# Adaptive-layer-norm attention followed by six local-attention feed-forward layers

A Trainium2 kernel in raw Bass, and a series of changes to it. Each change is traced through the code, then its result is given.

A first block runs a layer norm, attention and a residual over `x1`. A second layer norm, in four chunks of 512 columns (`ln_xc`, `ln_sq`, `ln_r`), then feeds `modulate`, which writes eight sequences of 256 columns each into `h0`, 257 columns apart. Six layers of eight sequences follow as 48 slots: the tensor engine multiplies into PSUM banks, the vector, scalar and GpSimd engines do the elementwise work, and the sync engine loads weights and moves values. Many buffers are views of one `arena` tile and reuse each other's bytes in successive phases. Hand-written semaphore counts alone order the engines; most waits carry an offset of `CREDIT`, and feed-forward work trails attention by `LAG` slots.

## The inputs

The reference program's inputs, by name, type and shape:

~~~text
L0_attn_emb: float32 [8, 256, 128]
L0_attn_W1: float32 [128, 128]
L0_attn_W2: float32 [128, 128]
L0_attn_W3: float32 [128, 128]
L0_attn_Wo: float32 [128, 128]
L0_ffn_Wqkv: float32 [6, 128, 3072]
L0_ffn_q_scale: float32 [6, 64]
L0_ffn_k_scale: float32 [6, 64]
L0_ffn_Wo: float32 [6, 1024, 128]
L0_ffn_ln_g: float32 [6, 128]
L0_ffn_ln_b: float32 [6, 128]
L0_ffn_W1: float32 [6, 128, 682]
L0_ffn_b1: float32 [6, 682]
L0_ffn_W2: float32 [6, 341, 128]
L0_ffn_b2: float32 [6, 128]
L0_c: float32 [8, 128]
L0_wmod: float32 [128, 768]
~~~

## The kernel

This version passes the check below. Parts that the changes do not touch are left out, as marked.

~~~python
from contextlib import ExitStack
import concourse.bass as bass
from concourse import mybir
ACT = mybir.ActivationFunctionType
ALU = mybir.AluOpType
AX = mybir.AxisListType
F32 = mybir.dt.float32
BF16 = mybir.dt.bfloat16
F32R = mybir.dt.float32r
P = 128
B, N, E = 8, 256, 128
T = B * N
DEPTH = 6
AH, AD = 8, 16
AG = E // AD
AW = 32
AT = N // AH
H, D = 16, 64
INNER = H * D
W = 32
SPAN = 64
U = N // P
HC = H // 2
VD = D + 1
ON = 66
VW = (H // 2) * (D + 1) + 8
HID = 341
HT = [(0, 128), (128, 128), (256, HID - 256)]
SLOTS = DEPTH * B
LAG = 3
CH = 512
NC = T // CH
HP = N + 1
NEG = -1e30
CREDIT = 8
LAST_BANKS = {SLOTS - 3: (7, 6, 1), SLOTS - 2: (4, 5, 2), SLOTS - 1: (7, 6, 1)}
C_ID, C_MEAN, C_SUM2, C_MASK = 0, 128, 256, 384
C_ROPE = C_MASK + 2 * SPAN
C_ROPE1 = C_ROPE + U * 4 * D
C_END = C_ROPE1 + AG * AT
L_G, L_B, L_B2, L_BA, L_BG, L_END = 0, 1, 2, 4, 7, 10
def build(nc, xT, w1s, w2s, w3T, woT, cT, wmod, wqkv, scales, wo, params, w1, w2, consts, out):
    with ExitStack() as ctx:
        def sb(name, shape, dt=F32):
            return ctx.enter_context(nc.sbuf_tensor(name, shape, dt))
        def sem(name):
            return ctx.enter_context(nc.semaphore(name))
# ... lines 48 to 78 left out
        rden = sb("rden", [P, H])
        f_a1 = sb("f_a1", [P, 2, CH])
        f_a2 = sb("f_a2", [P, CH])
        f_a3 = sb("f_a3", [P, NC, CH])
        f_x, f_c = f_a1[:, 0, 0:N], f_a1[:, 0, N:2 * N]
        f_y, f_r = f_a1[:, 1, 0:N], f_a1[:, 1, N:2 * N]
# ... lines 85 to 89 left out
        arena = sb("arena", [P, 14 * 1024])
        def take(at, *shape):
            n = 1
            for s in shape:
                n *= s
            assert at + n <= 14 * 1024
            v = arena[:, at:at + n]
            if len(shape) == 2:
                v = v.rearrange("p (a b) -> p a b", a=shape[0])
            elif len(shape) == 3:
                v = v.rearrange("p (a b c) -> p a b c", a=shape[0], b=shape[1])
            return v
        t_cos = take(0, U, 2, INNER)
        t_sin = take(4096, 2, INNER)
        sq = take(6144, 2, INNER)
        q_t = take(8192, H // 2, P)
        s_sb = take(9216, 2, HC, SPAN)
        p_t = take(10240, H // 2, P)
        o_n = take(11264, INNER)
        o_t = take(12288, H // 2, N)
        ln_xc = take(2048, NC, CH)
        ln_sq = take(4096, NC, CH)
        ln_r = take(6144, NC, CH)
        a_h = take(0, T)
        a_q = take(2048, AG, T // 4)
        a_k = take(6144, AG, T // 4)
        a_w1 = take(11264, AG, 2 * AD)
        a_w2 = take(11520, AG, 2 * AD)
        a_w3 = take(11776, E)
        a_wo = take(11904, E)
        a_cT = take(12032, B)
        a_sil = take(12040, B)
        a_wm = take(12288, 6 * E)
        a_v = (v_sb[:, :, :, :].rearrange("p u w c -> p (u w c)")[:, 0:4 * 2 * AH * 2 * AW]
               .rearrange("p (j i k d) -> p j i k d", j=4, i=2 * AH, k=2))
        a_qs = f_a1[:, 0, :].rearrange("p (k c t) -> p k c t", k=2, c=2)
        a_ks = f_a1[:, 1, :].rearrange("p (k t) -> p k t", k=2)
        a_vs = f_a2[:, :].rearrange("p (k j h d) -> p k j h d", k=2, j=4, h=2)
        a_p = take(0, 8, N)
        a_pts = [h[:, 0:2048].rearrange("p (a b c) -> p a b c", a=8, b=2) for h in (h1, h0)]
        a_of = take(10240, 2, P)
        a_o = f_a3[:, :, :].rearrange("p j (c b h d) -> p j c b h d", c=2, b=2, h=AH)
        a_o_i = f_a3[:, :, :].rearrange("p j (c i d) -> p j c i d", c=2, d=AD)
        a_max = sb("a_max", [P, 8])
        a_nmax = sb("a_nmax", [P, 8])
        a_rden = sb("a_rden", [P, 2, 4])
        ps = ctx.enter_context(nc.psum_tensor("ps", [P, 8, 512], F32))
        def pair_of_banks(g):
            return ps[:, 2 * g:2 * g + 2, :]
# ... lines 139 to 144 left out
        a_negated a_exped
        a_turned a_pt_ready a_pv a_o_copied a_o_turned a_recip a_o_ready a_out_mm x1_ready h0_ready
        f_shifted f_mean f_centred f_squared f_var f_log f_rstd f_normed f_scaled
        f_high f_split w1_high w1_ready
        f_gate_up f_value_up f_gated f_prod f_down f_done
        w_high wq_ready wk_ready wv_ready rope_even rope_odd x_high x_split q_proj k_proj v_proj squared roped
        normed guarded logged inverted rope_added q_scaled k_scaled q_turned k_turned q_copied k_copied v_copied v_moved
# ... lines 152 to 154 left out
        s = {n: sem(n) for n in names}
        x1_c = x1[:, :].rearrange("p (c t) -> p c t", c=NC)
        def ln_mean(pe, c):
            pe.matmul(ps[:, c, :], mean_w, x1_c[:, c, :], start=True, stop=True).then_inc(s["ln_mean"], 1)
        def ln_var(pe, c, k):
            pe.wait_ge(s["ln_squared"], NC * k + c + 1)
            pe.matmul(ps[:, 4 + c, :], mean_w, ln_sq[:, c, :], start=True, stop=True).then_inc(s["ln_var"], 1)
        def ln_centre(dve, c, k):
            dve.wait_ge(s["ln_mean"], NC * k + c + 1)
            dve.tensor_tensor(ln_xc[:, c, :], x1_c[:, c, :], ps[:, c, :], ALU.subtract).then_inc(s["ln_centred"], 1)
        def ln_divide(dve, c, k):
            dve.wait_ge(s["ln_rstd"], NC * k + c + 1)
            dve.wait_ge(s["ln_centred"], NC * k + c + 1)
            dve.tensor_tensor(ln_xc[:, c, :], ln_xc[:, c, :], ln_r[:, c, :], ALU.mult).then_inc(s["ln_normed"], 1)
        def ln_square(act, c, k):
            act.wait_ge(s["ln_centred"], NC * k + c + 1)
            act.activation(ln_sq[:, c, :], ln_xc[:, c, :], ACT.Square).then_inc(s["ln_squared"], 1)
        def ln_inverse(act, c, k):
            act.wait_ge(s["ln_var"], NC * k + c + 1)
            act.activation(ln_r[:, c, :], ps[:, 4 + c, :], ACT.Ln, bias=1e-5).then_inc(s["ln_log"], 1)
            act.wait_ge(s["ln_log"], NC * k + c + 1)
            act.activation(ln_r[:, c, :], ln_r[:, c, :], ACT.Exp, scale=-0.5).then_inc(s["ln_rstd"], 1)
        credited = """
        f_shifted f_mean f_centred f_squared f_var f_log f_rstd f_normed f_scaled
        f_high f_split w1_high w1_ready
        f_gate_up f_value_up f_gated f_prod f_down f_done
        w_high wq_ready wk_ready wv_ready rope_even rope_odd x_high x_split q_proj k_proj v_proj squared roped
        normed guarded logged inverted rope_added q_scaled k_scaled q_turned k_turned q_copied k_copied v_copied v_moved
# ... lines 183 to 186 left out
        def layer_of(f):
            return f >> 3
        def of_sequence(h, f, late=0):
            return h[:, bass.ds((f & (B - 1)) * HP + (1 - late), N)]
        def snap(engine, value):
            return value if isinstance(value, int) else engine.snap(value)
        block = ctx.enter_context(nc.Block())
        @block.sync
        def _(sp):
# ... lines 196 to 204 left out
            sp.dma_start(a_wo, woT).then_inc(s["a_loaded"], 16)
            def load_qkv(layer):
                sp.wait_ge(s["wv_ready"], CREDIT + 16 * layer)
                sp.dma_start(wqkv_sb[:, :], wqkv[layer, :, :]).then_inc(s["w_q_loaded"], 16)
                sp.wait_ge(s["rope_odd"], CREDIT + B * layer)
                sp.dma_start(scl[:, :, :], scales[layer, :, :].unsqueeze(0).to_broadcast([P, 4, D]))\
                  .then_inc(s["w_s_loaded"], 16)
            def load_out(layer):
                sp.wait_ge(s["projected"], CREDIT + B * layer)
                sp.dma_start(wo_sb[:, :, :], wo[layer, :, :].rearrange("(c p) e -> p c e", p=P))\
                  .then_inc(s["w_a_loaded"], 16)
            def load_up(layer):
                sp.wait_ge(s["w1_ready"], CREDIT + B * layer)
                sp.dma_start(w1_sb[:, :], w1[layer, :, :]).then_inc(s["w_1_loaded"], 16)
            def load_norm(layer):
                sp.wait_ge(s["f_scaled"], CREDIT + B * layer)
                sp.dma_start(par[:, L_G:L_B2], params[layer, :, L_G:L_B2]).then_inc(s["p_n_loaded"], 16)
            def load_hidden(layer):
                sp.wait_ge(s["f_prod"], CREDIT + 3 * B * layer)
                sp.dma_start(par[:, L_BA:L_END], params[layer, :, L_BA:L_END]).then_inc(s["p_h_loaded"], 16)
            def load_down(layer):
                sp.wait_ge(s["f_down"], CREDIT + B * layer)
                sp.dma_start(w2_sb[:, 0:2, :], w2[layer, 0:256, :].rearrange("(c p) e -> p c e", p=P))\
                  .then_inc(s["w_2_loaded"], 16)
                sp.dma_start(w2_sb[0:HT[2][1], 2, :], w2[layer, 256:HID, :]).then_inc(s["w_2_loaded"], 16)
                sp.wait_ge(s["f_done"], CREDIT + B * layer)
                sp.dma_start(par[:, L_B2:L_BA], params[layer, :, L_B2:L_BA]).then_inc(s["p_o_loaded"], 16)
            def move_v(pair, m):
                n = 2 * pair + m
                moved = CREDIT + 16 * (18 * pair + 10 * m)
                sp.wait_ge(s["v_copied"], CREDIT + n + 1)
                sp.wait_ge(s["v_moved"], moved)
                sp.wait_ge(s["attended"], CREDIT + 2 * n - 2)
                for w in range(4):
                    for c in range(2):
                        lo, hi = max(W * (w - 1), 0), W * (w + 1)
                        sp.dma_start(v_sb[D * c + SPAN - (hi - lo):D * c + SPAN, m, w, 0:H // 2 * VD],
                                     v_nat[lo:hi, c, :, :].rearrange("p h d -> p (h d)"))\
                          .then_inc(s["v_moved"], 16)
            def carry_v(pair):
                moved, done = CREDIT + 16 * (18 * pair + 8), CREDIT + 4 * pair
                sp.wait_ge(s["v_moved"], moved)
                sp.wait_ge(s["attended"], done)
                for c in range(2):
                    sp.dma_start(v_sb[D * c:D * c + W, 1, 0, 0:H // 2 * VD],
                                 v_sb[D * c + W:D * c + SPAN, 0, 3, 0:H // 2 * VD]).then_inc(s["v_moved"], 16)
            def two_steps(pair):
                move_v(pair, 0)
                carry_v(pair)
                move_v(pair, 1)
            def layer_body(layer, more):
                first = snap(sp, layer * B)
                if more:
                    load_qkv(layer + 1)
                load_up(layer)
                load_out(layer)
                two_steps(snap(sp, first + 1))
                load_norm(layer)
                two_steps(snap(sp, first + 2))
                load_hidden(layer)
                two_steps(snap(sp, first + 3))
                load_down(layer)
                with sp.Fori(LAG, B if more else B - 1) as b:
                    two_steps(sp.snap(first + b + 1))
            load_qkv(0)
            sp.wait_ge(s["zeroed"], 6)
            two_steps(0)
            layer_body(0, True)
            with sp.Fori(1, DEPTH - 1) as layer:
                layer_body(layer, True)
            layer_body(DEPTH - 1, False)
            for first, end in ((0, 2), (2, 4), (4, 6), (6, 7), (7, 8)):
                sp.wait_ge(s["final_done"], end)
                sp.dma_start(out[:, N * first:N * end], x1[:, N * first:N * end]).then_inc(s["stored"], 16)
            sp.wait_ge(s["stored"], 16 * 5)
        @block.gpsimd
        def _(pool):
            pool.memset(v_sb[:, :, :, :], 1.0).then_inc(s["a_zeroed"], 1)
            pool.memset(v_nat[:, :, :, :], 1.0).then_inc(s["zeroed"], 1)
            pool.memset(w1_hi[:, :, :].bitcast(F32), 0.0).then_inc(s["zeroed"], 1)
            pool.memset(w1_lo[:, :, :].bitcast(F32), 0.0).then_inc(s["zeroed"], 1)
            pool.memset(k_t[:, :, :], 0.0).then_inc(s["zeroed"], 1)
            def low(pair, m):
                n = 2 * pair + m
                col = (pair & (B - 1)) * HP + P * m
                pool.wait_ge(s["x_high"], CREDIT + 2 * n + 2)
                pool.tensor_tensor(x_lo[0:64, m, :], h0[0:64, bass.ds(col + 1, P)],
# ... lines 292 to 320 left out
            def split_up(layer):
                pool.wait_ge(s["w1_high"], CREDIT + layer + 1)
                pool.tensor_tensor(w1_lo[:, :, 0:HID], w1_sb[:, :].rearrange("p (k c) -> p k c", k=2),
                                   w1_hi[:, :, 0:HID].bitcast(F32), ALU.subtract).then_inc(s["w1_ready"], B)
# ... lines 325 to 335 left out
            def rest(f):
                pool.wait_ge(s["f_high"], CREDIT + f + 1)
                pool.tensor_tensor(f_lo[:, :], f_y, f_hi[:, :].bitcast(F32), ALU.subtract).then_inc(s["f_split"], 1)
            def slot(g, norm=True, ahead=True, more=True, after=None, layer=None):
                f = g - 2
                if norm:
                    divide(f)
                scale(g, 1)
                if ahead:
                    rotate(g + 1, 0, 0)
                    if after == 7:
                        split_weights(layer, 2)
                    low(g + 1, 1)
                if norm:
                    scale_norm(f)
                if ahead:
                    rotate(g + 1, 0, 1)
                    if after == 6:
                        table(layer, 0)
                    scale(g + 1, 0)
                    if after == 6:
                        split_weights(layer, 0)
                    rotate(g + 1, 1, 0)
                    if after == 6:
                        split_weights(layer, 1)
                    if more:
                        low(g + 2, 0)
                if norm:
                    rest(f)
                if ahead:
                    rotate(g + 1, 1, 1)
                    if after == 6:
                        table(layer, 1)
                    if after == 2:
                        split_up(layer)
# ... lines 371 to 410 left out
            with pool.Fori(SLOTS - 5, SLOTS - 2) as g:
                slot(pool.snap(g))
            slot(SLOTS - 2, more=False)
            slot(SLOTS - 1, ahead=False)
            for f in (SLOTS - 2, SLOTS - 1):
# ... lines 416 to 419 left out
        def _(pe):
            pe.wait_ge(s["mean_loaded"], 16)
            pe.wait_ge(s["x_loaded"], 16)
            for c in range(NC):
                ln_mean(pe, c)
            pe.wait_ge(s["mod_loaded"], 16)
# ... lines 426 to 428 left out
            mm.then_inc(s["mod_mm"], 1)
            for c in range(NC):
                if c == NC - 1:
                    pe.wait_ge(s["mod_ready"], 1)
                ln_var(pe, c, 0)
# ... lines 434 to 440 left out
            for n, w in enumerate((a_w1, a_w2)):
                for g in range(AG):
# ... lines 443 to 445 left out
                    for j in range(4):
                        mm = pe.matmul(ps[32 * j:32 * j + 32, i % 4, :], w[:, g, :],
                                       a_h[:, CH * j:CH * j + CH], start=True, stop=True)
                    mm.then_inc(s["a_proj"], 1)
            for g in range(AG):
# ... lines 451 to 483 left out
            def a_attend(i, k):
                pe.wait_ge(s["a_pt_ready"], CREDIT + 2 * i + 2)
                pe.wait_ge(s["a_v_staged"], i + 1)
                if not (isinstance(i, int) and i == 0):
                    pe.wait_ge(s["a_o_copied"], i)
                for c in range(2):
# ... lines 490 to 495 left out
            def a_turn_o(i):
# ... lines 497 to 500 left out
                mm.then_inc(s["a_o_turned"], 1)
            def a_step(i, k, turn_before=True, attend_before=True, more=True):
                if more:
                    a_scores(i + 1, 1 - k, 0)
                a_turn(i, 0)
                if turn_before:
                    a_turn_o(i - 2)
                if attend_before:
                    a_attend(i - 1, 1 - k)
                if more:
                    a_scores(i + 1, 1 - k, 1)
                a_turn(i, 1)
# ... lines 513 to 519 left out
            a_step(2 * AH - 2, 0)
            a_step(2 * AH - 1, 1, more=False)
            a_turn_o(2 * AH - 2)
            a_attend(2 * AH - 1, 1)
# ... lines 524 to 531 left out
            def x1_mean(c):
                pe.wait_ge(s["x1_ready"], 2 * c + 2)
                ln_mean(pe, c)
# ... lines 535 to 596 left out
            def scores(pair, m, g):
# ... lines 598 to 602 left out
                for w in range(2):
                    first = int(m == 0 and w == 0)
                    for c in range(2):
                        r = slice(D * c, D * c + D)
# ... lines 607 to 657 left out
            def project_out(pair, half):
                if half == 0:
                    pe.wait_ge(s["o_copied"], CREDIT + 2 * pair + 2)
                    pe.wait_ge(s["w_a_loaded"], 16 * layer_of(pair) + 16)
                    pe.wait_ge(s["centred"], CREDIT + 4 * pair + 5 if not isinstance(pair, int) or pair < SLOTS - 1
                               else CREDIT + 4 * pair + 4)
                for c in range(4 * half, 4 * half + 4):
# ... lines 665 to 668 left out
            def mean(f, bank=1):
                pe.wait_ge(s["f_shifted"], CREDIT + 2 * f + 2)
                pe.matmul(ps[:, bank, 0:N], mean_w, f_x, start=True, stop=True).then_inc(s["f_mean"], 1)
            def variance(f):
                pe.wait_ge(s["f_squared"], CREDIT + f + 1)
                pe.wait_ge(s["o_normed"], CREDIT + 4 * f + 8)
                pe.matmul(ps[:, 2, 0:N], mean_w, f_sq, start=True, stop=True).then_inc(s["f_var"], 1)
            def last_variance(f):
                pe.wait_ge(s["f_squared"], CREDIT + f + 1)
                pe.matmul(ps[:, 3, N:2 * N], mean_w, f_sq, start=True, stop=True).then_inc(s["f_var"], 1)
            def up(out, k, i):
                w = slice(P * i, P * i + P)
                pe.matmul(out, w1_lo[:, k, w], f_hi[:, :], start=True, stop=False, skip_group_check=True)
                pe.matmul(out, w1_hi[:, k, w], f_lo[:, :], start=False, stop=False, skip_group_check=True)
                return pe.matmul(out, w1_hi[:, k, w], f_hi[:, :], start=False, stop=True, skip_group_check=True)
            def gates_up(f):
                pe.wait_ge(s["f_split"], CREDIT + f + 1)
                pe.wait_ge(s["w1_ready"], CREDIT + f + 1)
                pe.wait_ge(s["v_copied"], CREDIT + 2 * (f + LAG) + 2)
                up(ps[:, 7, 0:N], 1, 2).then_inc(s["f_gate_up"], 1)
                pe.wait_ge(s["centred"], CREDIT + 4 * (f + LAG) + 1)
                up(ps[:, 1, 0:N], 1, 0)
                up(ps[:, 1, N:2 * N], 1, 1).then_inc(s["f_gate_up"], 1)
            def values_up(f):
                pe.wait_ge(s["f_gated"], CREDIT + 3 * f + 3)
                up(ps[:, 1, 0:N], 0, 0)
                up(ps[:, 1, N:2 * N], 0, 1).then_inc(s["f_value_up"], 1)
                pe.wait_ge(s["att_done"], CREDIT + f + LAG)
                up(ps[:, 0, 0:N], 0, 2).then_inc(s["f_value_up"], 1)
            def last_up(f):
                a, b, c = LAST_BANKS[f]
                pe.wait_ge(s["f_split"], CREDIT + f + 1)
                pe.wait_ge(s["w1_ready"], CREDIT + f + 1)
                up(ps[:, a, 0:N], 1, 2)
                up(ps[:, a, N:2 * N], 0, 2).then_inc(s["f_gate_up"], 1)
                up(ps[:, b, 0:N], 1, 0)
                up(ps[:, b, N:2 * N], 1, 1).then_inc(s["f_gate_up"], 1)
                up(ps[:, c, 0:N], 0, 0)
                up(ps[:, c, N:2 * N], 0, 1).then_inc(s["f_value_up"], 2)
            def down(f, bank=0):
                pe.wait_ge(s["f_prod"], CREDIT + 3 * f + 3)
                pe.wait_ge(s["w_2_loaded"], 32 * layer_of(f) + 32)
                for i in range(3):
                    size = HT[i][1]
                    mm = pe.matmul(ps[:, bank, 0:N], w2_sb[0:size, i, :], f_a[0:size, i, :],
                                   start=(i == 0), stop=(i == 2))
                mm.then_inc(s["f_down"], 1)
            def slot(g, out=True, ff=True, ahead=True):
                scores(g, 0, 0)
                scores(g, 0, 1)
                if ahead:
                    q(g + 1, 0)
                if ff:
                    gates_up(g - LAG)
                if out:
                    project_out(g - 1, 0)
                if ahead:
                    k(g + 1, 0, gates=ff)
                turn_p(g, 0, 0)
                if out:
                    project_out(g - 1, 1)
                turn_p(g, 0, 1)
                if ff:
                    values_up(g - LAG)
                attend(g, 0, 0)
                attend(g, 0, 1, over_q=ahead)
                turn_k(g, 1)
                turn_q(g, 1)
                if ahead:
                    v(g + 1, 0)
                turn_o(g, 0)
                scores(g, 1, 0)
                scores(g, 1, 1)
                if ahead:
                    q(g + 1, 1)
                    k(g + 1, 1)
                turn_p(g, 1, 0)
                if ff:
                    down(g - LAG)
                turn_p(g, 1, 1)
                if out:
                    mean(g - 1)
                attend(g, 1, 0)
                attend(g, 1, 1, over_q=ahead)
                if ahead:
                    turn_k(g + 1, 0)
                    turn_q(g + 1, 0)
                else:
                    pe.wait_ge(s["v_copied"], CREDIT + 2 * SLOTS)
                    pe.wait_ge(s["f_centred"], CREDIT + SLOTS - 1)
                    last_up(SLOTS - 3)
                if out:
                    variance(g - 1)
                if ahead:
                    v(g + 1, 1)
                if out:
                    pe.wait_ge(s["f_log"], CREDIT + g)
                turn_o(g, 1)
            pe.wait_ge(s["zeroed"], 6)
            pe.wait_ge(s["bf_ready"], 2)
            q(0, 0)
            pe.wait_ge(s["ln_log"], 2 * NC)
            k(0, 0)
            v(0, 0)
# ... lines 773 to 798 left out
        def _(act):
            act.preload_act_table_set("natural_log_exp_and_others")
            act.wait_ge(s["c_loaded"], 16)
            act.activation(a_sil, a_cT, ACT.Exp, scale=-1.0).then_inc(s["silu_e"], 1)
            for c in range(NC):
                ln_square(act, c, 0)
            act.wait_ge(s["mod_mm"], 1)
            act.activation(mod[:, :, :].rearrange("p k b -> p (k b)"), ps[:, 7, 0:6 * B], ACT.Copy)\
               .then_inc(s["mod_ready"], 1)
            for c in range(NC):
                ln_inverse(act, c, 0)
            def round_weights(layer, j):
# ... lines 811 to 814 left out
            def round_up(layer):
                act.wait_ge(s["w_1_loaded"], 16 * layer + 16)
                act.wait_ge(s["f_value_up"], CREDIT + 2 * B * layer)
                act.activation(w1_hi[:, :, 0:HID], w1_sb[:, :].rearrange("p (k c) -> p k c", k=2), ACT.Copy)\
                   .then_inc(s["w1_high"], 1)
# ... lines 820 to 846 left out
            def a_step(i, k):
                a_exps(i, 0)
                a_copy_p(i - 1, 1 - k, 1)
                a_exps(i, 1)
                a_copy_p(i, k, 0)
# ... lines 852 to 859 left out
            def high(pair, m):
                n = 2 * pair + m
                col = (pair & (B - 1)) * HP + P * m
                act.wait_ge(s["v_proj"], CREDIT + n - 1)
                act.wait_ge(s["f_done"], CREDIT + pair - (B - 1))
                act.activation(x_hi[0:64, m, :], h0[0:64, bass.ds(col + 1, P)], ACT.Copy).then_inc(s["x_high"], 1)
                act.activation(x_hi[64:128, m, :], h0[64:128, bass.ds(col, P)], ACT.Copy).then_inc(s["x_high"], 1)
            def square_of(pair, m, j):
                n = 2 * pair + m
                act.wait_ge(s["roped"], CREDIT + 4 * n + 2 * j + 2)
                act.wait_ge(s["normed"], CREDIT + 2 * n)
                act.activation(sq[:, j, :], pair_of_banks((1, 3)[j]).rearrange("p a b -> p (a b)"),
                               ACT.Square).then_inc(s["squared"], 1)
            def inverse_norms(pair, m):
                n = 2 * pair + m
                act.wait_ge(s["guarded"], CREDIT + n + 1)
                act.activation(norml[:, :], norm2[:, :], ACT.Ln, scale=2.0 ** 24).then_inc(s["logged"], 1)
                act.wait_ge(s["logged"], CREDIT + n + 1)
                act.wait_ge(s["q_scaled"], CREDIT + n)
                act.wait_ge(s["k_scaled"], CREDIT + n)
                act.activation(rnorm[:, :], norml[:, :], ACT.Exp, scale=-0.5, bias=8.317766166719343)\
                   .then_inc(s["inverted"], 1)
            def copy_q(pair, m):
                n = 2 * pair + m
                act.wait_ge(s["q_turned"], CREDIT + n + 1)
                act.wait_ge(s["scored"], CREDIT + 2 * n)
                act.activation(q_t.rearrange("p c (t k) -> p t c k", t=2),
                               pair_of_banks(2).rearrange("p t (c k) -> p t c k", c=8), ACT.Copy)\
                   .then_inc(s["q_copied"], 1)
            def copy_k(pair, m):
                n = 2 * pair + m
                act.wait_ge(s["k_turned"], CREDIT + n + 1)
                act.wait_ge(s["scored"], CREDIT + 2 * n)
                src = pair_of_banks(0).rearrange("p t (c k) -> p t c k", c=8)
                act.activation(k_t[:, :, W + P * m:W + P * m + P].rearrange("p c (t k) -> p t c k", t=2), src,
                               ACT.Copy).then_inc(s["k_copied"], 1)
            def copy_v(pair, m):
                act.wait_ge(s["v_proj"], CREDIT + 2 * pair + m + 1)
                act.wait_ge(s["v_moved"], CREDIT + 16 * (18 * pair + 8 * m))
                act.activation(v_nat[:, :, :, 0:D].rearrange("p c h d -> p h c d"),
                               pair_of_banks(3).rearrange("p a (h c d) -> p (a h) c d", h=4, c=2),
                               ACT.Copy).then_inc(s["v_copied"], 1)
# ... lines 902 to 936 left out
            def round_norm(f):
                act.wait_ge(s["f_scaled"], CREDIT + f + 1)
                act.wait_ge(s["f_value_up"], CREDIT + 2 * f)
                act.activation(f_hi[:, :], f_y, ACT.Copy).then_inc(s["f_high"], 1)
            def gates(f, gate_2=7, gates_01=1):
                act.wait_ge(s["p_h_loaded"], 16 * layer_of(f) + 16)
                act.wait_ge(s["f_prod"], CREDIT + 3 * f)
                for i in (2, 0, 1):
                    size = HT[i][1]
                    if i != 1:
                        act.wait_ge(s["f_gate_up"], CREDIT + 2 * f + (1 if i == 2 else 2))
                    act.activation(f_g[0:size, i, :], ps[0:size, gate_2 if i == 2 else gates_01, N * (i % 2):][:, 0:N],
                                   ACT.Gelu, bias=par[0:size, L_BG + i:L_BG + i + 1]).then_inc(s["f_gated"], 1)
            def slot(g, ff=True, norm=True, out=True, ahead=True, more=True, after=None, layer=None):
                if ff:
                    act.preload_act_table_set("gelu_and_others")
                    gates(g - LAG)
                    act.preload_act_table_set("natural_log_exp_and_others")
                exps(g, 0, 0)
                if after == 7:
                    round_weights(layer, 2)
                copy_p(g, 0, 0)
                exps(g, 0, 1)
                if ahead:
                    high(g + 1, 1)
                copy_p(g, 0, 1)
                if ahead:
                    square_of(g + 1, 0, 0)
                    square_of(g + 1, 0, 1)
                copy_k(g, 1)
                copy_q(g, 1)
                if out:
                    shift(g - 1)
                copy_o(g, 0)
                if ahead:
                    copy_v(g + 1, 0)
                    inverse_norms(g + 1, 0)
                exps(g, 1, 0)
                if norm:
                    round_norm(g - 2)
                if after == 6:
                    round_weights(layer, 0)
                if after == 2:
                    round_up(layer)
                copy_p(g, 1, 0)
                exps(g, 1, 1)
                if more:
                    high(g + 2, 0)
                copy_p(g, 1, 1)
                if after == 6:
                    round_weights(layer, 1)
                if ahead:
                    square_of(g + 1, 1, 0)
                if out:
                    square(g - 1)
                if ahead:
                    square_of(g + 1, 1, 1)
                    copy_k(g + 1, 0)
                if out:
                    inverse_deviation(g - 1)
                if ahead:
                    copy_q(g + 1, 0)
                copy_o(g, 1)
                if ahead:
                    copy_v(g + 1, 1)
                    inverse_norms(g + 1, 1)
            ln_square(act, 0, 1)
            ln_square(act, 1, 1)
            ln_inverse(act, 0, 1)
            ln_square(act, 2, 1)
            ln_inverse(act, 1, 1)
            ln_square(act, 3, 1)
            act.wait_ge(s["zeroed"], 6)
            act.wait_ge(s["h0_ready"], 1)
            high(0, 0)
            high(0, 1)
            ln_inverse(act, 2, 1)
            ln_inverse(act, 3, 1)
            square_of(0, 0, 0)
            square_of(0, 0, 1)
            copy_v(0, 0)
            act.wait_ge(s["h0_ready"], B)
            high(1, 0)
            inverse_norms(0, 0)
            square_of(0, 1, 0)
            square_of(0, 1, 1)
            copy_k(0, 0)
            copy_q(0, 0)
            copy_v(0, 1)
            inverse_norms(0, 1)
            slot(0, ff=False, norm=False, out=False)
            slot(1, ff=False, norm=False)
            slot(2, ff=False, after=2, layer=0)
            with act.Fori(0, DEPTH - 1) as layer:
                first = act.snap(layer * B)
                with act.Fori(LAG, 6) as b:
                    slot(act.snap(first + b))
                slot(act.snap(first + 6), after=6, layer=layer + 1)
                slot(act.snap(first + 7), after=7, layer=layer + 1)
                with act.Fori(8, 10) as b:
                    slot(act.snap(first + b))
                slot(act.snap(first + 10), after=2, layer=layer + 1)
            with act.Fori(SLOTS - 5, SLOTS - 2) as g:
                slot(act.snap(g))
            slot(SLOTS - 2, more=False)
            slot(SLOTS - 1, ahead=False, more=False)
            act.preload_act_table_set("gelu_and_others")
            gates(SLOTS - 3, 7, 6)
            round_norm(SLOTS - 2)
            shift(SLOTS - 1)
            square(SLOTS - 1)
            act.preload_act_table_set("natural_log_exp_and_others")
# ... lines 1049 to 1054 left out
        def _(dve):
# ... lines 1056 to 1063 left out
            dve.wait_ge(s["x_loaded"], 16)
            for c in range(NC):
                ln_centre(dve, c, 0)
            dve.wait_ge(s["mod_ready"], 1)
# ... lines 1068 to 1096 left out
            for n, dst in enumerate((a_q, a_k)):
                for g in range(AG):
                    i = n * AG + g
                    dve.wait_ge(s["a_proj"], i + 1)
                    dve.tensor_tensor(dst[:, g, :].rearrange("p (i t) -> p i t", t=AT),
                                      ps[:, i % 4, :].rearrange("p (i t) -> p i t", t=AT),
                                      tab[:, g, :].unsqueeze(1).to_broadcast([P, CH // AT, AT]), ALU.mult)\
                       .then_inc(s["a_roped"], 1)
            def a_stage(i, k):
                if not isinstance(i, int) or i >= 2:
                    dve.wait_ge(s["a_scored"], CREDIT + 2 * i - 2)
                dve.tensor_copy(a_qs[:, k, :, :].rearrange("p c (g t) -> p c g t", g=AG),
# ... lines 1109 to 1125 left out
            def a_normalise(i):
# ... lines 1127 to 1130 left out
                dve.tensor_tensor(a_o_i[:, :, :, bass.ds(i, 1), :].rearrange("p j c i d -> p c j (i d)"),
                                  o[:, :, :, 0:AD], a_rden[:, :, :].unsqueeze(3).to_broadcast([P, 2, 4, AD]),
                                  ALU.mult).then_inc(s["a_o_ready"], 1)
            def a_step(i, k, turned=True, attended=True, more=True, stage=True):
                if stage:
                    a_stage(i + 2, k)
                if more:
                    a_maximum(i + 1, 0)
                if turned:
                    a_normalise(i - 2)
                if attended:
                    a_copy_o(i - 1)
                if more:
                    a_maximum(i + 1, 1)
            dve.wait_ge(s["a_roped"], 2 * AG)
# ... lines 1146 to 1155 left out
            a_step(2 * AH - 2, 0, stage=False)
            a_step(2 * AH - 1, 1, more=False, stage=False)
            a_normalise(2 * AH - 2)
            a_copy_o(2 * AH - 1)
            a_normalise(2 * AH - 1)
            def a_residual(c):
                dve.wait_ge(s["a_out_mm"], c + 1)
                for b in (2 * c, 2 * c + 1):
                    dve.scalar_tensor_tensor(x1[:, N * b:N * b + N], ps[:, c, N * (b % 2):][:, 0:N],
                                             gate[:, 0, b:b + 1], x1[:, N * b:N * b + N], ALU.mult, ALU.add)\
                       .then_inc(s["x1_ready"], 1)
            def modulate(c):
                ln_divide(dve, c, 1)
                dve.wait_ge(s["ln_normed"], NC + c + 1)
                for b in (2 * c, 2 * c + 1):
                    dve.tensor_scalar(h0[:, HP * b + 1:HP * b + HP], xc[:, N * b:N * b + N], mod[:, 4, b:b + 1],
                                      mod[:, 3, b:b + 1], ALU.mult, ALU.add).then_inc(s["h0_ready"], 1)
            a_residual(0)
            a_residual(1)
            ln_centre(dve, 0, 1)
            a_residual(2)
            ln_centre(dve, 1, 1)
            a_residual(3)
            ln_centre(dve, 2, 1)
            dve.wait_ge(s["zeroed"], 6)
            modulate(0)
            ln_centre(dve, 3, 1)
            for c in range(1, NC):
                modulate(c)
            def rope_products(pair, m, j):
                n = 2 * pair + m
                dve.wait_ge(s["rope_odd" if m else "rope_even"], CREDIT + pair + 1)
                dve.wait_ge(s["q_proj" if j == 0 else "k_proj"], CREDIT + n + 1)
                dve.wait_ge(s["q_turned" if j == 0 else "k_turned"], CREDIT + n - 1)
                dve.wait_ge(s["rope_added"], CREDIT + 2 * n - 1 + j)
                src = pair_of_banks((1, 3)[j])
                tc, ts = rope[:, m, 2 * j, :], rope[:, m, 2 * j + 1, :]
                dve.tensor_tensor(t_cos[:, m, j, :].rearrange("p (h d) -> p h d", h=H),
                                  src.rearrange("p a (h d) -> p (a h) d", h=8),
                                  tc.unsqueeze(1).to_broadcast([P, H, D]), ALU.mult).then_inc(s["roped"], 1)
                dve.tensor_tensor(t_sin[:, j, :].rearrange("p (h s d) -> p h s d", h=H, s=2),
                                  src.rearrange("p a (h s d) -> p (a h) s d", h=8, s=2)[:, :, ::-1, :],
                                  ts.rearrange("p (s d) -> p s d", s=2).unsqueeze(1)
                                  .to_broadcast([P, H, 2, D // 2]), ALU.mult).then_inc(s["roped"], 1)
            def norms(pair, m):
                n = 2 * pair + m
                for j in range(2):
                    dve.wait_ge(s["squared"], CREDIT + 2 * n + 1 + j)
                    dve.wait_ge(s["logged"], CREDIT + n)
                    dve.tensor_reduce(norm2[:, H * j:H * j + H], sq[:, j, :].rearrange("p (h d) -> p h d", h=H),
                                      AX.X, ALU.add).then_inc(s["normed"], 1)
                dve.wait_ge(s["normed"], CREDIT + 2 * n + 2)
                dve.tensor_scalar(norm2[:, :], norm2[:, :], 1e-24, None, ALU.max).then_inc(s["guarded"], 1)
# ... lines 1209 to 1240 left out
            def products(f, values_01=ps[:, 1, :], value_2=ps[:, 0, 0:N]):
                dve.wait_ge(s["f_down"], CREDIT + f)
                dve.wait_ge(s["p_h_loaded"], 16 * layer_of(f) + 16)
                for i in range(3):
# ... lines 1245 to 1247 left out
                    if i != 1:
                        dve.wait_ge(s["f_value_up"], CREDIT + 2 * f + (1 if i == 0 else 2))
                    dve.scalar_tensor_tensor(f_a[0:size, i, :],
                                             (value_2 if i == 2 else values_01[:, N * i:N * i + N])[0:size],
# ... lines 1252 to 1258 left out
            def slot(g, out=True, ff=True, ahead=True):
                centre(g, 0, 0)
                centre(g, 0, 1)
                if ahead:
                    rope_products(g + 1, 0, 0)
                    rope_products(g + 1, 0, 1)
                if out:
                    residual(g - 1)
                if ff:
                    products(g - LAG)
                normalise(g, 0, 0)
                normalise(g, 0, 1)
                if ahead:
                    norms(g + 1, 0)
                centre(g, 1, 0)
                centre(g, 1, 1)
                if ahead:
                    rope_products(g + 1, 1, 0)
                    rope_products(g + 1, 1, 1)
                if ff:
                    add(g - LAG)
                if out:
                    subtract_mean(g - 1)
                normalise(g, 1, 0)
                normalise(g, 1, 1)
                if ahead:
                    norms(g + 1, 1)
            def final(b):
                dve.wait_ge(s["f_done"], CREDIT + SLOTS - B + b + 1)
                dve.scalar_tensor_tensor(x1[:, N * b:N * b + N], h0[:, HP * b + 1:HP * b + HP], gate[:, 1, b:b + 1],
                                         x1[:, N * b:N * b + N], ALU.mult, ALU.add).then_inc(s["final_done"], 1)
            dve.wait_ge(s["h0_ready"], B)
            dve.wait_ge(s["a_pt_ready"], CREDIT + 4 * AH)
            dve.wait_ge(s["a_pv"], CREDIT + 2 * AH)
            for m in range(U):
                rope_products(0, m, 0)
                rope_products(0, m, 1)
                norms(0, m)
            dve.memset(h1[:, :].rearrange("p (b t) -> p b t", b=B)[:, :, 0:1], 0.0)
            slot(0, out=False, ff=False)
            with dve.Fori(1, LAG) as g:
                slot(dve.snap(g), ff=False)
            with dve.Fori(LAG, SLOTS - 1) as g:
                slot(dve.snap(g))
            slot(SLOTS - 1, ahead=False)
            def last(f):
                a, b, c = LAST_BANKS[f]
                products(f, ps[:, c, :], ps[:, a, N:2 * N])
            for b in range(B - LAG):
                final(b)
            last(SLOTS - 3)
            residual(SLOTS - 1)
            add(SLOTS - 3, 7)
            final(B - 3)
            subtract_mean(SLOTS - 1, 3)
            last(SLOTS - 2)
            add(SLOTS - 2, 4)
            final(B - 2)
            last(SLOTS - 1)
            add(SLOTS - 1, 7)
            final(B - 1)
def constants():
# ... lines 1321 to 1350 left out
    c[:, C_ROPE1:] = np.tile(both.transpose(2, 1, 0).reshape(2 * AD, AG * AT), (4, 1))
    return c
def kernel(**inputs):
# ... lines 1354 to 1358 left out
    def stacked(w):
        w = w.reshape(AG, AD // 2, 2, E)
        return np.stack([w, w[:, :, ::-1]], 1).reshape(AG * 2 * AD, E).T
    def tiles(b):
        return np.pad(b, ((0, 0), (0, 3 * P - HID))).reshape(DEPTH, 3, P).transpose(0, 2, 1)
# ... lines 1364 to 1385 left out
    args = [nc.dram_tensor(n, a.shape, mybir.dt.from_np(a.dtype), kind="ExternalInput").ap()
            for n, a in arrays.items()]
    out = nc.dram_tensor("out", (E, T), F32, kind="ExternalOutput").ap()
# ... lines 1389 to 1392 left out
~~~

## The check

Each version is built for the chip and then run in the instruction-level simulator with its race detector on. The run must end, and the outputs must be finite and agree with the reference within bounds. A version can fail by a data race (a PSUM bank conflict among them), a semaphore race, a deadlock, NaN or inf, wrong values, a read of memory that it has not written, or a refusal by the build. The simulator fills memory that was never written with NaN and refuses most reads of bytes that still belong to an earlier tile.

## Change 1, to the kernel above

~~~diff
--- before.py
+++ after.py
@@ -109,7 +109,7 @@
         o_t = take(12288, H // 2, N)
         ln_xc = take(2048, NC, CH)
         ln_sq = take(4096, NC, CH)
-        ln_r = take(6144, NC, CH)
+        ln_r = take(12288, NC, CH)
         a_h = take(0, T)
         a_q = take(2048, AG, T // 4)
         a_k = take(6144, AG, T // 4)
@@ -254,19 +254,22 @@
                 move_v(pair, 1)
             def layer_body(layer, more):
                 first = snap(sp, layer * B)
-                if more:
-                    load_qkv(layer + 1)
-                load_up(layer)
-                load_out(layer)
+                if not isinstance(layer, int) or layer > 0:
+                    load_up(layer)
+                    load_out(layer)
                 two_steps(snap(sp, first + 1))
                 load_norm(layer)
                 two_steps(snap(sp, first + 2))
                 load_hidden(layer)
                 two_steps(snap(sp, first + 3))
                 load_down(layer)
+                if more:
+                    load_qkv(layer + 1)
                 with sp.Fori(LAG, B if more else B - 1) as b:
                     two_steps(sp.snap(first + b + 1))
             load_qkv(0)
+            load_up(0)
+            load_out(0)
             sp.wait_ge(s["zeroed"], 6)
             two_steps(0)
             layer_body(0, True)
@@ -1014,10 +1017,10 @@
             ln_inverse(act, 3, 1)
             square_of(0, 0, 0)
             square_of(0, 0, 1)
+            inverse_norms(0, 0)
             copy_v(0, 0)
             act.wait_ge(s["h0_ready"], B)
             high(1, 0)
-            inverse_norms(0, 0)
             square_of(0, 1, 0)
             square_of(0, 1, 1)
             copy_k(0, 0)
@@ -1180,8 +1183,6 @@
             dve.wait_ge(s["zeroed"], 6)
             modulate(0)
             ln_centre(dve, 3, 1)
-            for c in range(1, NC):
-                modulate(c)
             def rope_products(pair, m, j):
                 n = 2 * pair + m
                 dve.wait_ge(s["rope_odd" if m else "rope_even"], CREDIT + pair + 1)
@@ -1287,13 +1288,16 @@
                 dve.wait_ge(s["f_done"], CREDIT + SLOTS - B + b + 1)
                 dve.scalar_tensor_tensor(x1[:, N * b:N * b + N], h0[:, HP * b + 1:HP * b + HP], gate[:, 1, b:b + 1],
                                          x1[:, N * b:N * b + N], ALU.mult, ALU.add).then_inc(s["final_done"], 1)
-            dve.wait_ge(s["h0_ready"], B)
             dve.wait_ge(s["a_pt_ready"], CREDIT + 4 * AH)
             dve.wait_ge(s["a_pv"], CREDIT + 2 * AH)
-            for m in range(U):
-                rope_products(0, m, 0)
-                rope_products(0, m, 1)
-                norms(0, m)
+            rope_products(0, 0, 0)
+            rope_products(0, 0, 1)
+            norms(0, 0)
+            for c in range(1, NC):
+                modulate(c)
+            rope_products(0, 1, 0)
+            rope_products(0, 1, 1)
+            norms(0, 1)
             dve.memset(h1[:, :].rearrange("p (b t) -> p b t", b=B)[:, :, 0:1], 0.0)
             slot(0, out=False, ff=False)
             with dve.Fori(1, LAG) as g:
~~~

The change moves `ln_r` to 12288, defers `modulate(1..3)` behind `norms(0, 0)` without the vector engine's `h0_ready` wait, runs `inverse_norms(0, 0)` earlier, and reorders the weight loads. Two things are to be checked: whether `modulate` has finished reading `ln_xc` when `rope_products(0, 1, j)` writes `t_cos[:, 1]`, and whether each `load_up`, `load_out` and `load_qkv` is issued once per layer, before its consumers.

`ln_xc` starts at 2048, so its chunk 3 fills 3584 to 4095 of the arena; `t_cos[:, 1, 1]` fills 3072 to 4095. `modulate(3)` issues `ln_divide`, waits for `ln_normed` of 8, then reads chunk 3 in the `tensor_scalar` calls for b = 6 and 7. That wait covers vector work up to `ln_divide`, hence all reads of chunks 0 to 2. `rope_products(0, 1, 1)` waits on `rope_odd`, `k_proj`, `k_turned` and `rope_added`, which concern sequence 0. Only `h0_ready` counts the two last reads, and no wait of the vector engine before this write names it. The write of `t_cos[:, 1, 1]` is unordered with them: a race on the arena.

The broken rule is the detector's. Two vector instructions stand between, and the Trainium skill's VectorE page reports that one removes a stale same-engine read-after-write.

`load_up` and `load_out` run for 0 up front, are skipped in `layer_body(0, True)`, and run for 1 to 5 in the later bodies. `load_qkv` runs for 0, then for `layer + 1` from 1 to 5. The loads hold.

Verdict: it fails with a data race.

Result: the version failed with a data race.

~~~text
RaceCondition: Single-core race (core 0)
WRITE(arena) without proper synchronization with prior op READ(arena) which is DVE instruction #221, but this WRITE is only synchronized with DVE instructions through #220.
Prior Instruction I-7480 : DVE TensorScalarPtr wait:S[ln_normed]>=8 out=[dt.float32@h0_set+1543:[[2056, 128], [1, 256]]] in=[dt.float32@arena_set+3584:[[14336, 128], [1, 256]], dt.float32@mod_set+38:[[48, 128], [1, 1]], dt.float32@mod_set+30:[[48, 128], [1, 1]]] op0=AluOpType.mult reverse0=False op1=AluOpType.add reverse1=False apply_transpose=False is_tensor_scalar_addr=False is_scalar_tensor_tensor=False is_tensor_tensor_scan=False negate_second_output=False  update:S[h0_ready]++1
[cut]
~~~

## Change 2, to the kernel above

~~~diff
--- before.py
+++ after.py
@@ -1014,10 +1014,10 @@
             ln_inverse(act, 3, 1)
             square_of(0, 0, 0)
             square_of(0, 0, 1)
+            inverse_norms(0, 0)
             copy_v(0, 0)
-            act.wait_ge(s["h0_ready"], B)
+            act.wait_ge(s["h0_ready"], 2)
             high(1, 0)
-            inverse_norms(0, 0)
             square_of(0, 1, 0)
             square_of(0, 1, 1)
             copy_k(0, 0)
~~~

The change runs `inverse_norms(0, 0)` before `copy_v(0, 0)` on the scalar engine and lowers its `h0_ready` wait from `B` to 2. Two things are to be checked: whether every later `high` reads columns of `h0` that `modulate` is already ordered to have written, and whether `guarded` can reach the count `inverse_norms(0, 0)` awaits without needing `copy_v(0, 0)` first.

`high(1, 0)` reads columns 257 to 385 of `h0`, the region of sequence 1, and `modulate(0)` writes sequences 0 and 1, which raises `h0_ready` to 2. Sequence 2 is first read by `high(g + 2, 0)` in `slot(0)`. The vector engine issues all four `modulate` calls, then `dve.wait_ge(s["h0_ready"], B)`, and only then `rope_products(0, 0, 0)`. The scalar engine's `square_of(0, 0, 0)` waits for `roped` of CREDIT + 2, which those products post, and it precedes `high(1, 0)`. Every `high` from pair 1 onward is thus ordered behind all eight writes.

`inverse_norms(0, 0)` awaits `guarded` of CREDIT + 1 from `norms(0, 0)`. That needs `squared` of CREDIT + 1 and CREDIT + 2, posted by the two `square_of` calls ahead of it, and `logged` of only CREDIT. The products before it need `q(0, 0)` and `k(0, 0)`, which the tensor engine issues before `v(0, 0)`. `copy_v(0, 0)` posts `v_copied`, which none of these waits needs beyond CREDIT. No circle forms, and `norms(0, 1)` still waits for `logged` of CREDIT + 1 before rewriting `norm2`.

Verdict: it passes the check.

Result: the version passed the check.

## Change 3, to the kernel above

~~~diff
--- before.py
+++ after.py
@@ -109,7 +109,7 @@
         o_t = take(12288, H // 2, N)
         ln_xc = take(2048, NC, CH)
         ln_sq = take(4096, NC, CH)
-        ln_r = take(6144, NC, CH)
+        ln_r = take(12288, NC, CH)
         a_h = take(0, T)
         a_q = take(2048, AG, T // 4)
         a_k = take(6144, AG, T // 4)
@@ -254,19 +254,22 @@
                 move_v(pair, 1)
             def layer_body(layer, more):
                 first = snap(sp, layer * B)
-                if more:
-                    load_qkv(layer + 1)
-                load_up(layer)
-                load_out(layer)
+                if not isinstance(layer, int) or layer > 0:
+                    load_up(layer)
+                    load_out(layer)
                 two_steps(snap(sp, first + 1))
                 load_norm(layer)
                 two_steps(snap(sp, first + 2))
                 load_hidden(layer)
                 two_steps(snap(sp, first + 3))
                 load_down(layer)
+                if more:
+                    load_qkv(layer + 1)
                 with sp.Fori(LAG, B if more else B - 1) as b:
                     two_steps(sp.snap(first + b + 1))
             load_qkv(0)
+            load_up(0)
+            load_out(0)
             sp.wait_ge(s["zeroed"], 6)
             two_steps(0)
             layer_body(0, True)
@@ -1014,16 +1017,17 @@
             ln_inverse(act, 3, 1)
             square_of(0, 0, 0)
             square_of(0, 0, 1)
+            inverse_norms(0, 0)
             copy_v(0, 0)
-            act.wait_ge(s["h0_ready"], B)
+            act.wait_ge(s["h0_ready"], 2)
             high(1, 0)
-            inverse_norms(0, 0)
             square_of(0, 1, 0)
             square_of(0, 1, 1)
             copy_k(0, 0)
             copy_q(0, 0)
             copy_v(0, 1)
             inverse_norms(0, 1)
+            act.wait_ge(s["h0_ready"], B)
             slot(0, ff=False, norm=False, out=False)
             slot(1, ff=False, norm=False)
             slot(2, ff=False, after=2, layer=0)
~~~

The change moves `ln_r` to 12288, reorders the weight loads, runs `inverse_norms(0, 0)` earlier, and splits the scalar engine's `h0_ready` wait into 2 and, before `slot(0)`, `B`. Two things are to be checked: whether `ln_r` overlaps no live data of `a_wm` or `o_t`, and whether `load_up`, `load_out` and `load_qkv` each run once per layer without a circular wait.

`ln_r` now fills 12288 to 14335; `a_wm` fills 12288 to 13055 and `o_t` the whole range, while `a_sil` ends at 12047. The scalar engine first writes `ln_r` in `ln_inverse(act, c, 0)`, after `act.wait_ge(s["mod_mm"], 1)`, which the last modulation matmul posts, so `a_wm` is dead. The last reads of `ln_r` are the `ln_divide` calls in `modulate`; `h0_ready` of B, awaited before `slot(0)`, comes after all of them. `copy_o`, called from `slot`, therefore finds the range free.

`load_up(0)` and `load_out(0)` run up front, and `layer_body(0, True)` skips them because 0 is an int not above 0. The loop serves 1 to 4 and the last body 5, so `w_1_loaded` and `w_a_loaded` stand at 16 * layer + 16. `load_qkv` runs for 0, then for 1 to 5.

`load_qkv(layer + 1)` follows `load_down(layer)`, whose waits ask only for the preceding layer's `f_down` and `f_done`. Its own `wv_ready` and `rope_odd` counts belong to the current layer's preparation, and `round_weights(layer + 1, 0)` comes in `slot(first + 6)`. No wait points back.

Verdict: it passes the check.

Result: the version passed the check.

## Change 4, on top of change 3

~~~diff
--- before.py
+++ after.py
@@ -109,7 +109,7 @@
         o_t = take(12288, H // 2, N)
         ln_xc = take(2048, NC, CH)
         ln_sq = take(4096, NC, CH)
-        ln_r = take(12288, NC, CH)
+        ln_r = take(6144, NC, CH)
         a_h = take(0, T)
         a_q = take(2048, AG, T // 4)
         a_k = take(6144, AG, T // 4)
@@ -1184,8 +1184,6 @@
             dve.wait_ge(s["zeroed"], 6)
             modulate(0)
             ln_centre(dve, 3, 1)
-            for c in range(1, NC):
-                modulate(c)
             def rope_products(pair, m, j):
                 n = 2 * pair + m
                 dve.wait_ge(s["rope_odd" if m else "rope_even"], CREDIT + pair + 1)
@@ -1291,13 +1289,17 @@
                 dve.wait_ge(s["f_done"], CREDIT + SLOTS - B + b + 1)
                 dve.scalar_tensor_tensor(x1[:, N * b:N * b + N], h0[:, HP * b + 1:HP * b + HP], gate[:, 1, b:b + 1],
                                          x1[:, N * b:N * b + N], ALU.mult, ALU.add).then_inc(s["final_done"], 1)
-            dve.wait_ge(s["h0_ready"], B)
             dve.wait_ge(s["a_pt_ready"], CREDIT + 4 * AH)
             dve.wait_ge(s["a_pv"], CREDIT + 2 * AH)
-            for m in range(U):
-                rope_products(0, m, 0)
-                rope_products(0, m, 1)
-                norms(0, m)
+            rope_products(0, 0, 0)
+            rope_products(0, 0, 1)
+            norms(0, 0)
+            for c in range(1, NC):
+                modulate(c)
+            dve.wait_ge(s["h0_ready"], B)
+            rope_products(0, 1, 0)
+            rope_products(0, 1, 1)
+            norms(0, 1)
             dve.memset(h1[:, :].rearrange("p (b t) -> p b t", b=B)[:, :, 0:1], 0.0)
             slot(0, out=False, ff=False)
             with dve.Fori(1, LAG) as g:
~~~

The change returns `ln_r` to 6144 and defers `modulate(1..3)` behind `norms(0, 0)`, with the vector engine's `h0_ready` wait after them. Two things are to be checked: whether the `ln_r` chunks that `modulate(1..3)` reads still hold their values after `square_of(0, 0, j)` writes `sq`, and whether `modulate` is done with `ln_xc` before `rope_products(0, 1, j)` writes `t_cos[:, 1]`.

`ln_r` is at 6144, so chunk 3 fills 7680 to 8191, and `sq[:, 1]` fills 7168 to 8191. The scalar engine ends `ln_inverse(act, 3, 1)` with an Exp into chunk 3, posting `ln_rstd` of 8, and goes on to `square_of(0, 0, 1)`. Its own wait on `ln_log` of 8 covers the Ln of chunk 3 but not that Exp; the tensor engine's `pe.wait_ge(s["ln_log"], 2 * NC)` covers no more. `square_of` waits for `roped` of CREDIT + 4, posted by `rope_products(0, 0, 1)`, and before that product the vector engine has waited for `ln_rstd` of at most 5, in `modulate(0)`. The wait for 8 sits in `modulate(3)`, now behind `norms(0, 0)`. Two writes to chunk 3 are unordered: a race.

A second fault follows. `norms(0, 0)` waits for both squares, so `modulate(1)` to `modulate(3)` multiply by squares in place of `ln_r`, which gives wrong values on a chip. The Square write precedes those reads, so the race is met first.

`dve.wait_ge(s["h0_ready"], B)` stands before `rope_products(0, 1, 0)`, so the reuse of `ln_xc` is ordered.

Verdict: it fails with a data race.

Result: the version failed with a data race.

~~~text
RaceCondition: Single-core race (core 0)
WRITE(arena) without proper synchronization with prior op WRITE(arena) which is Activation instruction #217, but this WRITE is only synchronized with Activation instructions through #216.
Prior Instruction I-5157 : ACT Activation wait:S[ln_log]>=8 out=[dt.float32@arena_set+7680:[[14336, 128], [1, 512]]] in=[dt.float32@arena_set+7680:[[14336, 128], [1, 512]], 0, -0.5, 0] func=ActivationFunctionType.Exp  update:S[ln_rstd]++1
Current Instruction I-5163 : ACT Activation wait:S[normed]>=8 out=[dt.float32@arena_set+7168:[[14336, 128], [1, 1024]]] in=[dt.float32@ps_set+3072:[[4096, 128], [1, 1024]], 0, 1, 0] func=ActivationFunctionType.Square  update:S[squared]++1
~~~

## Change 5, on top of change 2

~~~diff
--- before.py
+++ after.py
@@ -109,7 +109,7 @@
         o_t = take(12288, H // 2, N)
         ln_xc = take(2048, NC, CH)
         ln_sq = take(4096, NC, CH)
-        ln_r = take(6144, NC, CH)
+        ln_r = take(12288, NC, CH)
         a_h = take(0, T)
         a_q = take(2048, AG, T // 4)
         a_k = take(6144, AG, T // 4)
@@ -264,6 +264,8 @@
                 load_hidden(layer)
                 two_steps(snap(sp, first + 3))
                 load_down(layer)
+                if more:
+                    load_qkv(layer + 1)
                 with sp.Fori(LAG, B if more else B - 1) as b:
                     two_steps(sp.snap(first + b + 1))
             load_qkv(0)
@@ -1024,6 +1026,7 @@
             copy_q(0, 0)
             copy_v(0, 1)
             inverse_norms(0, 1)
+            act.wait_ge(s["h0_ready"], B)
             slot(0, ff=False, norm=False, out=False)
             slot(1, ff=False, norm=False)
             slot(2, ff=False, after=2, layer=0)
@@ -1287,13 +1290,17 @@
                 dve.wait_ge(s["f_done"], CREDIT + SLOTS - B + b + 1)
                 dve.scalar_tensor_tensor(x1[:, N * b:N * b + N], h0[:, HP * b + 1:HP * b + HP], gate[:, 1, b:b + 1],
                                          x1[:, N * b:N * b + N], ALU.mult, ALU.add).then_inc(s["final_done"], 1)
-            dve.wait_ge(s["h0_ready"], B)
             dve.wait_ge(s["a_pt_ready"], CREDIT + 4 * AH)
             dve.wait_ge(s["a_pv"], CREDIT + 2 * AH)
-            for m in range(U):
-                rope_products(0, m, 0)
-                rope_products(0, m, 1)
-                norms(0, m)
+            rope_products(0, 0, 0)
+            rope_products(0, 0, 1)
+            norms(0, 0)
+            for c in range(1, NC):
+                modulate(c)
+            dve.wait_ge(s["h0_ready"], B)
+            rope_products(0, 1, 0)
+            rope_products(0, 1, 1)
+            norms(0, 1)
             dve.memset(h1[:, :].rearrange("p (b t) -> p b t", b=B)[:, :, 0:1], 0.0)
             slot(0, out=False, ff=False)
             with dve.Fori(1, LAG) as g:
~~~

The change moves `ln_r` to 12288, adds a `load_qkv(layer + 1)` call after `load_down`, adds a `modulate(1..3)` loop after `norms(0, 0)`, and places the `h0_ready` waits for `B` later. Two things are to be checked: whether `wqkv_sb` is written and `w_q_loaded` raised once per layer, and whether each chunk of `ln_xc` is multiplied by `ln_r` exactly once.

`load_qkv(0)` raises `w_q_loaded` to 16. `layer_body(0, True)` calls `load_qkv(1)` at its top and again after `load_down(0)`, giving 32 and 48. The repeat waits for the same `wv_ready` of CREDIT + 16, already met, so it rewrites `wqkv_sb` unheld by readers of layer 1's weights. That is a fault, but the sync engine reaches it only after `two_steps` for pair 3, whose `v_copied` of CREDIT + 8 is posted in the scalar engine's `slot(2)`.

The loop of `modulate(1)` to `modulate(3)` still follows `ln_centre(dve, 3, 1)`, and a second one follows `norms(0, 0)`, ahead of `slot(0)`. The first loop leaves `ln_normed` at 8. In the second, `ln_divide` rewrites `ln_xc[:, 1, :]`, and `dve.wait_ge(s["ln_normed"], NC + c + 1)` asks for 6, which already holds. The `tensor_scalar` for b = 2 reads that chunk with nothing ordering it behind the write.

The Trainium skill's VectorE page says the drain between vector instructions does not make a same-engine read-after-write safe, and no instruction stands between these two. Each of these chunks is also multiplied by `ln_r` twice, so the values are wrong besides the race.

Verdict: it fails with a data race.

Result: the version failed with a data race.

~~~text
RaceCondition: Single-core race (core 0)
READ(arena) without proper synchronization with prior op WRITE(arena) which is DVE instruction #223, but this READ is only synchronized with DVE instructions through #221.
Prior Instruction I-7493 : DVE TensorTensor wait:S[ln_centred]>=6 out=[dt.float32@arena_set+2560:[[14336, 128], [1, 512]]] in=[dt.float32@arena_set+2560:[[14336, 128], [1, 512]], dt.float32@arena_set+12800:[[14336, 128], [1, 512]]] op=AluOpType.mult  update:S[ln_normed]++1
[cut]
~~~

## Change 6, on top of change 3

This one passes the check and is taken as given; later changes start from it.

~~~diff
--- before.py
+++ after.py
@@ -1027,7 +1027,6 @@
             copy_q(0, 0)
             copy_v(0, 1)
             inverse_norms(0, 1)
-            act.wait_ge(s["h0_ready"], B)
             slot(0, ff=False, norm=False, out=False)
             slot(1, ff=False, norm=False)
             slot(2, ff=False, after=2, layer=0)
@@ -1184,8 +1183,6 @@
             dve.wait_ge(s["zeroed"], 6)
             modulate(0)
             ln_centre(dve, 3, 1)
-            for c in range(1, NC):
-                modulate(c)
             def rope_products(pair, m, j):
                 n = 2 * pair + m
                 dve.wait_ge(s["rope_odd" if m else "rope_even"], CREDIT + pair + 1)
@@ -1291,13 +1288,17 @@
                 dve.wait_ge(s["f_done"], CREDIT + SLOTS - B + b + 1)
                 dve.scalar_tensor_tensor(x1[:, N * b:N * b + N], h0[:, HP * b + 1:HP * b + HP], gate[:, 1, b:b + 1],
                                          x1[:, N * b:N * b + N], ALU.mult, ALU.add).then_inc(s["final_done"], 1)
-            dve.wait_ge(s["h0_ready"], B)
             dve.wait_ge(s["a_pt_ready"], CREDIT + 4 * AH)
             dve.wait_ge(s["a_pv"], CREDIT + 2 * AH)
-            for m in range(U):
-                rope_products(0, m, 0)
-                rope_products(0, m, 1)
-                norms(0, m)
+            rope_products(0, 0, 0)
+            rope_products(0, 0, 1)
+            norms(0, 0)
+            for c in range(1, NC):
+                modulate(c)
+            dve.wait_ge(s["h0_ready"], B)
+            rope_products(0, 1, 0)
+            rope_products(0, 1, 1)
+            norms(0, 1)
             dve.memset(h1[:, :].rearrange("p (b t) -> p b t", b=B)[:, :, 0:1], 0.0)
             slot(0, out=False, ff=False)
             with dve.Fori(1, LAG) as g:
~~~

## Change 7, on top of change 6

~~~diff
--- before.py
+++ after.py
@@ -1027,6 +1027,7 @@
             copy_q(0, 0)
             copy_v(0, 1)
             inverse_norms(0, 1)
+            act.wait_ge(s["h0_ready"], B)
             slot(0, ff=False, norm=False, out=False)
             slot(1, ff=False, norm=False)
             slot(2, ff=False, after=2, layer=0)
@@ -1183,6 +1184,8 @@
             dve.wait_ge(s["zeroed"], 6)
             modulate(0)
             ln_centre(dve, 3, 1)
+            for c in range(1, NC):
+                modulate(c)
             def rope_products(pair, m, j):
                 n = 2 * pair + m
                 dve.wait_ge(s["rope_odd" if m else "rope_even"], CREDIT + pair + 1)
~~~

The change restores the scalar engine's `h0_ready` wait for `B` before `slot(0)` and adds a `modulate(1..3)` loop after `ln_centre(dve, 3, 1)`. Two things are to be checked: whether `h0_ready` reaching `B` means that all of `h0` holds its final values, and whether each chunk of `ln_xc` is multiplied by `ln_r` exactly once across all calls of `modulate`.

`modulate(0)` raises `h0_ready` to 2, and the loop after `ln_centre(dve, 3, 1)` raises it to 8. The loop after `norms(0, 0)` is still there and writes sequences 2 to 7 of `h0` again, for counts 9 to 14. The scalar engine's wait for B before `slot(0)` and the vector engine's before `rope_products(0, 1, 0)` are both met by the first loop. A count of B therefore does not cover the second set of writes to `h0`.

`ln_normed` stands at 8 once the first loop is done. In the second loop `ln_divide(dve, 1, 1)` multiplies `ln_xc[:, 1, :]` by `ln_r[:, 1, :]` in place, and the next line, `dve.wait_ge(s["ln_normed"], NC + c + 1)`, asks for 6. It passes at once, so the `tensor_scalar` for b = 2 reads the chunk with no wait on the multiply just issued: a race on the arena between two vector instructions.

Chunks 1 to 3 are also multiplied by `ln_r` twice, which would leave sequences 2 to 7 scaled by the squared inverse deviation; the unordered read of chunk 1 comes before any use of those values.

Verdict: it fails with a data race.

Result: the version failed with a data race.

~~~text
RaceCondition: Single-core race (core 0)
READ(arena) without proper synchronization with prior op WRITE(arena) which is DVE instruction #223, but this READ is only synchronized with DVE instructions through #221.
Prior Instruction I-7485 : DVE TensorTensor wait:S[ln_centred]>=6 out=[dt.float32@arena_set+2560:[[14336, 128], [1, 512]]] in=[dt.float32@arena_set+2560:[[14336, 128], [1, 512]], dt.float32@arena_set+12800:[[14336, 128], [1, 512]]] op=AluOpType.mult  update:S[ln_normed]++1
[cut]
~~~
